# A change to a kernel

A Trainium2 kernel in raw Bass. Each change is traced through the code before it is run; then its result is given, and at the end why.

## The inputs

From the reference program:

~~~python
kernel_name = 'mk_gnn_resnorm_d1_gnn_r8_14d9f1'
_drawn_inputs = setup_inputs
def setup_inputs(seed: int=0):
    np.random.seed(seed)
    _w = jnp.asarray
    def _rec_inputs():
        import jax
        import jax.numpy as jnp
        _gk = jax.random.key(seed)
        x = -0.0006008 + 1.001 * jax.random.normal(jax.random.fold_in(_gk, 1), (6250, 256), jnp.float32)
        src = jax.random.randint(jax.random.fold_in(_gk, 2), (100000,), 0, 6250, jnp.int32)
        dst = jax.random.randint(jax.random.fold_in(_gk, 3), (100000,), 0, 6250, jnp.int32)
        _o = jnp.argsort(dst, stable=True)
        src = src[_o]
        dst = dst[_o]
        return (x, src, dst)
    x, src, dst = _rec_inputs()
    def _L0_gnn_setup():
        import jax, jax.numpy as jnp
        import numpy as np
        N_NODES = 1250
        N_EDGES = 40000
        D = 256
        key = jax.random.key(seed)
        k1, k2, k3, k4, k5 = jax.random.split(key, 5)
        x = jax.random.normal(k1, (N_NODES, D), dtype=jnp.float32)
        src = jax.random.randint(k2, (N_EDGES,), 0, N_NODES, dtype=jnp.int32)
        dst = jax.random.randint(k3, (N_EDGES,), 0, N_NODES, dtype=jnp.int32)
        s = 1.0 / np.sqrt(D)
        theta_w = jax.random.uniform(k4, (D, D), jnp.float32, -s, s)
        theta_b = jnp.zeros((D,), jnp.float32)
        phi_w = jax.random.uniform(k5, (D, D), jnp.float32, -s, s)
        phi_b = jnp.zeros((D,), jnp.float32)
        return {'x': x, 'src': src, 'dst': dst, 'theta_w': theta_w, 'theta_b': theta_b, 'phi_w': phi_w, 'phi_b': phi_b}
    _L0_gnn_all = _L0_gnn_setup()
    _L0_gnn_in = {k: v for k, v in _L0_gnn_all.items() if k in ('theta_w', 'theta_b', 'phi_w', 'phi_b')}
    del _L0_gnn_all
    return {'x': x, 'src': src, 'dst': dst, 'L0_gnn_theta_w': _L0_gnn_in['theta_w'], 'L0_gnn_theta_b': _L0_gnn_in['theta_b'], 'L0_gnn_phi_w': _L0_gnn_in['phi_w'], 'L0_gnn_phi_b': _L0_gnn_in['phi_b']}
def setup_inputs(seed=0):
    import zlib
    import numpy as np
    out = dict(_drawn_inputs(seed))
    spreads = {'L0_gnn_theta_b': (0.0, 0.1), 'L0_gnn_phi_b': (0.0, 0.1)}
    factors = {}
    for name, (base, spread) in spreads.items():
        noise = np.random.default_rng([zlib.crc32(name.encode()), seed]).standard_normal(out[name].shape)
        drawn = base * np.exp(spread * noise) if base else spread * noise
        out[name] = jnp.asarray(drawn.astype(out[name].dtype))
    for name, factor in factors.items():
        out[name] = (out[name] * factor).astype(out[name].dtype)
    return out
~~~

## The kernel

This version passes the check below. Parts that the changes do not touch are left out, as marked.

~~~python
from contextlib import ExitStack
import concourse.bass as bass
from concourse import mybir
P = 128
ALU = mybir.AluOpType
ACT = mybir.ActivationFunctionType
F32 = mybir.dt.float32
BF16 = mybir.dt.bfloat16
I32 = mybir.dt.int32
I16 = mybir.dt.int16
AX_X = mybir.AxisListType.X
FLT_MAX = 3.4028234663852886e38
EPS = 1e-5
CHUNK = 7
PARTS = (4, 3)
GROUP = 3
HELD = 6
EARLY = 51
EARLY_GROUPS = [8 + 2 * e for e in range(EARLY)]
SPLITS = 3
AT_ONCE = 4
HOT = 6
PRODUCT_SPANS = ((27, 61, 6), (61, 95, 6), (95, 123, 6), (123, 151, 6), (151, 179, 6), (179, 205, 6), (205, 231, 5))
def build(nc, x, xt, src_first, src, src_t, dst, theta_t, phi_t, theta_b, phi_b, out):
    N, D = x.shape
    NT = (N + P - 1) // P
    KC = D // P
    STEPS = src.shape[1]
    CHUNKS = NT // CHUNK
    SLOTS = HELD * GROUP
    HALF = 2 * D
    EMPTY = P * STEPS
    FAR = 1 << 20
    LAST_ROWS = N - (NT - 1) * P
    assert NT % CHUNK == 0 and CHUNKS % 2 == 1 and D % P == 0 and sum(PARTS) == CHUNK
    assert HALF < STEPS <= 2 * HALF and NT * P <= 1 << 13 and 2 * CHUNK <= SLOTS
    START = list(range(0, STEPS, GROUP))
    STOP = [min(k + GROUP, STEPS) for k in START]
    NG = len(START)
    EARLY_OF = {START[g]: e for e, g in enumerate(EARLY_GROUPS)}
    TURN_ROW_AT = {2 * e: e for e in range(EARLY)}
    TURNED_ROW_AT = {2 * e + 1: e for e in range(EARLY)}
    CONVERTED_AT = {2 * e + 3: e for e in range(EARLY)}
    PAIRS = (NT + 1) // 2
    PRODUCTS = len(PRODUCT_SPANS)
    HOT_AT = {g: [] for g in range(NG)}
    PRODUCT_OF = {}
    BATCH_GROUPS = []
    for b, (begin, stop, apart) in enumerate(PRODUCT_SPANS):
        for t in range(NT):
            HOT_AT[begin + 4 + t * (stop - begin - 4) // NT].append((b, t))
        first = stop + 6 if stop % 2 else stop + 7
        BATCH_GROUPS.append([first + apart * j for j in range(AT_ONCE)])
        for j, g in enumerate(BATCH_GROUPS[b]):
            assert START[g] not in EARLY_OF and g < NG and (b + 1 == PRODUCTS or g < PRODUCT_SPANS[b + 1][1] + 2)
            PRODUCT_OF[START[g]] = (b, j)
    SPLIT_BY = PAIRS + 2
    EVACUATE_AT = {stop: b for b, (_, stop, _) in enumerate(PRODUCT_SPANS)}
    TURN_AT = {stop + 1: b for b, (_, stop, _) in enumerate(PRODUCT_SPANS)}
    FAR_AT = {stop + 2: b for b, (_, stop, _) in enumerate(PRODUCT_SPANS)}
    SOURCES_AT = {begin - 6: b for b, (begin, _, _) in enumerate(PRODUCT_SPANS)}
    SHORT_AT = {begin: b for b, (begin, _, _) in enumerate(PRODUCT_SPANS)}
    assert SPLIT_BY <= PRODUCT_SPANS[0][0]
    MARK_AT = {4 + 4 * t: t for t in range(NT)}
    SIGN_AT = {6 + 4 * t: t for t in range(NT)}
    EDGES_AT, ENDS_AT = 4 + 4 * NT, 8 + 4 * NT
    A_FROM = PRODUCT_SPANS[-1][1] + 3
    A_AT = {A_FROM + i: [t for t in (2 * i, 2 * i + 1) if t < NT] for i in range((NT + 1) // 2)}
    X_TILES = 4
    X_AT = {112 + 8 * i: i for i in range((NT - 1) // X_TILES)}
    EMPTIED = EARLY_GROUPS[-1] + 1
    LATE = NG - 8
    KEPT = START[LATE]
    LATE_STEPS = STEPS - KEPT
    assert ENDS_AT < LATE
    assert (NT - 1) % X_TILES == 0 and EMPTIED < min(X_AT) and max(X_AT) < NG
    assert ENDS_AT < NG and max(A_AT) < NG and max(CONVERTED_AT) < LATE and max(SIGN_AT) < EDGES_AT
    GATHERED = [k for k in range(STEPS) if k not in EARLY_OF and k not in PRODUCT_OF]
    PLACE = {k: i % SLOTS for i, k in enumerate(GATHERED)}
    LANDED = 8
# ... lines 81 to 84 left out
    TAIL = [(NT - 1, 1, SLOTS - 2)]
    TAIL += [(4 * i, 4, 4 * (i % 4)) for i in range((NT - 1) // 4 - 1)]
    TAIL += [(NT - 5, 2, 12), (NT - 3, 1, 14), (NT - 2, 1, 15)]
    LAST_USER = []
    for j, (_, n, slot) in enumerate(TAIL):
        LAST_USER.append(max((i for i in range(j) if TAIL[i][2] < slot + n and slot < TAIL[i][2] + TAIL[i][1]),
                             default=None))
    NORMALISED = [sum(n for _, n, _ in TAIL[:j + 1]) for j in range(len(TAIL))]
    ON_ACT = {j: slot + n - 1 for j, (_, n, slot) in enumerate(TAIL) if n == 4}
    BY_ACT = [sum(i <= j for i in ON_ACT) for j in range(len(TAIL))]
    with ExitStack() as ctx:
        def sb(name, shape, dt=F32):
            return ctx.enter_context(nc.sbuf_tensor(name, shape, dt))
        def ps(name, shape):
            return ctx.enter_context(nc.psum_tensor(name, shape, F32))
        def sem(name):
            return ctx.enter_context(nc.semaphore(name))
        b_table = nc.dram_tensor("b_table", (NT * P, D), F32).ap()
        runmax = nc.dram_tensor("runmax", (P * STEPS + 1, D), F32).ap()
        kept_by_p = runmax[0:P * KEPT].rearrange("(p k) d -> p k d", p=P)
        late_by_p = runmax[P * KEPT:P * STEPS].rearrange("(p k) d -> p k d", p=P)
        shared = sb("shared", [P, NT * D * SPLITS // 2])
        xt_sb = shared[:, 0:2 * CHUNK * D].rearrange("p (j k n) -> p j k n", k=KC, n=P)
        split = shared[:].bitcast(BF16).rearrange("p (s t d) -> p s t d", s=SPLITS, d=D)
        a_sb = shared[:, 0:NT * D].rearrange("p (t d) -> p t d", d=D)
        xt_late = shared[:, NT * D:(NT + 2 * CHUNK) * D].rearrange("p (j k n) -> p j k n", k=KC, n=P)
        assert (NT + 2 * CHUNK) * D <= NT * D * SPLITS // 2
        work = sb("work", [P, 4 * D + max(4 * D, HOT * AT_ONCE * P // 2)])
        b_pair = work[:, 0:4 * D].rearrange("p (i j d) -> p i j d", i=2, d=D)
        rest = work[:, 4 * D:8 * D].rearrange("p (i j d) -> p i j d", i=2, d=D)
        turned = work[:, 0:KC * AT_ONCE * P].rearrange("p (k e) -> p k e", k=KC)
        hot = work[:, 4 * D:4 * D + HOT * AT_ONCE * P // 2].bitcast(BF16).rearrange("p (i e) -> p i e", i=HOT)
        assert KC * AT_ONCE * P <= 4 * D
        far = sb("far", [P, AT_ONCE, D])
        sources = sb("sources", [P, AT_ONCE, P], I32)
        short_sources = sb("short_sources", [P, 2, AT_ONCE * P], I16)
        theta_sb = sb("theta_sb", [P, KC, D])
        diff_sb = sb("diff_sb", [P, KC, D])
        bias = sb("bias", [P, D])
        bias2 = sb("bias2", [P, D])
        early = sb("early", [P, max(EARLY, NT), D])
        x_sb = early[:, 0:NT, :]
        rows = sb("rows", [P, SLOTS, D])
# ... lines 128 to 139 left out
        node = sb("node", [P, NT])
# ... lines 141 to 154 left out
        part = sb("part", [P, 1])
        ident = sb("ident", [P, P])
# ... lines 157 to 173 left out
        hist_flat = hist[:].rearrange("p u d -> p (u d)")
        dwin = hist_flat[:, 0:STEPS + 2].bitcast(I32)
        flag = hist_flat[:, 1000:1000 + STEPS]
        pos = hist_flat[:, 2000:2000 + STEPS]
        pos_i = hist_flat[:, 3000:3000 + STEPS].bitcast(I32)
        assert STEPS + 2 <= 1000 and (SLOTS - 1) * D >= 3000 + STEPS
        acc = ps("acc", [P, 4, D])
        ps_t = ps("ps_t", [P, 2, D])
        ps_b = ps("ps_b", [P, 2, D])
        ps_a = [ps("ps_a0", [P, 2, D]), ps("ps_a1", [P, 2, D])]
# ... lines 184 to 187 left out
        b_psum = [acc[:, 0, :], acc[:, 2, :], ps_t[:, 0, :], ps_b[:, 0, :], ps_a[0][:, 0, :], ps_a[1][:, 0, :],
# ... lines 189 to 198 left out
        s_bmm = sem("b_tile_in_psum")
        s_bev = sem("b_tile_evacuated")
        s_bout = [sem(f"b_chunk_written{h}") for h in range(2)]
        s_prep = sem("prep_steps")
        s_const = sem("constants_ready")
# ... lines 204 to 210 left out
        s_cbe = sem("converted_rows_copied")
# ... lines 212 to 220 left out
        s_pair = [sem(f"table_pair_loaded{i}") for i in range(2)]
        s_split1 = sem("first_parts_made")
        s_rest = sem("rests_made")
        s_split2 = sem("second_parts_made")
        s_split3 = sem("third_parts_made")
        s_sources = sem("sources_loaded")
        s_short = sem("sources_shortened")
        s_hot = sem("one_hots_made")
        s_hotused = sem("one_hots_used")
        s_prodev = sem("products_evacuated")
        s_turned = sem("products_turned")
        s_far = sem("turned_products_evacuated")
# ... lines 233 to 237 left out
        s_aev = sem("a_tile_evacuated")
# ... lines 239 to 262 left out
        def _(sp):
            by_chunk = xt.rearrange("(c j) p k n -> c p j (k n)", j=CHUNK)
            xt_flat = xt_sb.rearrange("p j k n -> p j (k n)")
            late_flat = xt_late.rearrange("p j k n -> p j (k n)")
            table = b_table.rearrange("(c j p) d -> c p j d", j=CHUNK, p=P)
            def load(c, part):
                h = c % 2
                at = slice(PARTS[0] * part, PARTS[0] + PARTS[1] * part)
                sp.dma_start(xt_flat[:, h * CHUNK + at.start:h * CHUNK + at.stop],
                             by_chunk[c][:, at]).then_inc(s_xt[h][part], 16)
            sp.dma_start(idx_first[:], src_first).then_inc(s_first, 16)
            sp.dma_start(theta_sb[:], theta_t.rearrange("(c p) d -> p c d", p=P)).then_inc(s_w, 16)
            sp.dma_start(diff_sb[:], phi_t.rearrange("(c p) d -> p c d", p=P)).then_inc(s_w, 16)
            for c in range(2):
                for part in range(2):
                    load(c, part)
            for c in range(CHUNKS):
# ... lines 280 to 285 left out
                sp.wait_ge(s_bev, (c + 1) * CHUNK)
                sp.dma_start(table[c], rows[:, h * CHUNK:(h + 1) * CHUNK, :]).then_inc(s_bout[h], 16)
            sp.wait_ge(s_none, 1)
            sp.dma_start(runmax[EMPTY:EMPTY + 1, :], none[0:1, :]).then_inc(s_noneout, 16)
            by_load = x[0:(NT - 1) * P].rearrange("(c t p) d -> c p t d", p=P, t=X_TILES)
            def load_tile(t):
                if t >= 2 * CHUNK:
                    sp.wait_ge(s_amm, t - 2 * CHUNK + 1)
                sp.dma_start(late_flat[:, t % (2 * CHUNK)],
                             xt[t].rearrange("p k n -> p (k n)")).then_inc(s_at[t % (2 * CHUNK)], 16)
            pairs = b_table.rearrange("(t p) d -> p t d", p=P)
            by_step = src_t.rearrange("(a k) e -> a k e", a=1)
            def load_pair(i):
                if i >= 2:
                    sp.wait_ge(s_rest, i - 1)
                n = min(2, NT - 2 * i)
                sp.dma_start(b_pair[:, i % 2, 0:n], pairs[:, 2 * i:2 * i + n]).then_inc(s_pair[i % 2], 16)
            sp.wait_ge(s_bout[0], 16 * (CHUNKS + 1) // 2)
            sp.wait_ge(s_bout[1], 16 * (CHUNKS // 2))
            for i in range(2):
                load_pair(i)
            for g in range(NG):
                if 1 <= g < PAIRS - 1:
                    load_pair(g + 1)
                if g in SOURCES_AT:
                    b = SOURCES_AT[g]
                    if b:
                        sp.wait_ge(s_short, b)
                    k0, apart = START[BATCH_GROUPS[b][0]], START[BATCH_GROUPS[b][1]] - START[BATCH_GROUPS[b][0]]
                    sp.dma_start(sources[:], by_step[:, k0:k0 + (AT_ONCE - 1) * apart + 1:apart, :].broadcast_to(
                        [P, AT_ONCE, P])).then_inc(s_sources, 16)
# ... lines 317 to 347 left out
        def _(pool):
            nc.gpsimd.iota(cols_i[:], pattern=[[1, P]], base=0, channel_multiplier=0).then_inc(s_iota, 1)
            nc.gpsimd.iota(part_i[:], pattern=[[1, 1]], base=0, channel_multiplier=1).then_inc(s_iota, 1)
            nc.gpsimd.iota(pos_i, pattern=[[1, STEPS]], base=0, channel_multiplier=0).then_inc(s_iota, 1)
            pool.wait_ge(s_first, 16)
            for e in range(EARLY):
                pool.indirect_dma_start(
                    out=early[:, e, :], out_offset=None, in_=x,
                    in_offset=bass.IndirectOffsetOnAxis(ap=idx_first[:, e:e + 1], axis=0)
                ).then_inc(s_xrows, 16)
            pool.wait_ge(s_idx, 16)
            pool.wait_ge(s_bout[0], 16 * (CHUNKS + 1) // 2)
            pool.wait_ge(s_bout[1], 16 * (CHUNKS // 2))
            for g in range(NG):
                these = [k for k in range(START[g], STOP[g]) if k in PLACE]
                last = GATHERED.index(these[-1])
                if last >= SLOTS:
                    pool.wait_ge(s_fold, GATHERED[last - SLOTS] + 1)
                for k in these:
                    pool.indirect_dma_start(
                        out=rows[:, PLACE[k], :], out_offset=None, in_=b_table,
                        in_offset=bass.IndirectOffsetOnAxis(ap=idx[:, k:k + 1], axis=0)
                    ).then_inc(s_got[g % LANDED] if k < STEPS - 1 else s_got_end, 16)
            for i in range(HELD):
                pool.wait_ge(s_hout[i], 16 * len(range(i, LATE, HELD)))
            pool.indirect_dma_start(
                out=fix[:], out_offset=None, in_=runmax[0:P * KEPT],
                in_offset=bass.IndirectOffsetOnAxis(ap=fix_row[:], axis=0),
                bounds_check=P * KEPT - 1, oob_is_err=False).then_inc(s_fixin, 16)
            pool.wait_ge(s_ends, 1)
            pool.wait_ge(s_noneout, 16)
            for i in range(HELD):
                pool.wait_ge(s_hout[i], 16 * len(range(i, NG, HELD)))
            pool.wait_ge(s_fixed, 1)
            pool.indirect_dma_start(
                out=runmax, out_offset=bass.IndirectOffsetOnAxis(ap=fix_row[:], axis=0), in_=late_max[:],
                in_offset=None, bounds_check=P * STEPS - 1, oob_is_err=False).then_inc(s_fixout, 16)
            pool.wait_ge(s_fixout, 16)
            for j, (t, n, slot) in enumerate(TAIL):
                if LAST_USER[j] is not None:
                    pool.wait_ge(s_taken, LAST_USER[j] + 1)
                for i in range(n):
                    pool.indirect_dma_start(
                        out=rows[:, slot + i, :], out_offset=None, in_=runmax,
                        in_offset=bass.IndirectOffsetOnAxis(ap=end_row[:, t + i:t + i + 1], axis=0)
                    ).then_inc(s_max[j], 16)
        @block.scalar
        def _(act):
# ... lines 396 to 399 left out
            for t in range(NT):
                c, j = divmod(t, CHUNK)
                if j == 0 and c >= 2:
                    act.wait_ge(s_bout[c % 2], 16 * (c // 2))
                act.wait_ge(s_bmm, t + 1)
                nc.scalar.copy(rows[:, c % 2 * CHUNK + j, :], b_psum[j]).then_inc(s_bev, 1)
            act.wait_ge(s_const, 1)
            act.wait_ge(s_xrows, 16 * EARLY)
            for g in range(NG):
                if 2 <= g < PAIRS + 2:
                    i = g - 2
                    n = min(2, NT - 2 * i)
                    act.wait_ge(s_rest, i + 1)
                    nc.scalar.copy(split[:, 1, 2 * i:2 * i + n, :], rest[:, i % 2, 0:n]).then_inc(s_split2, 1)
                if g < PAIRS:
                    n = min(2, NT - 2 * g)
                    act.wait_ge(s_pair[g % 2], 16 * (g // 2 + 1))
                    nc.scalar.copy(split[:, 0, 2 * g:2 * g + n, :], b_pair[:, g % 2, 0:n]).then_inc(s_split1, 1)
# ... lines 418 to 437 left out
                if g in SHORT_AT:
                    b = SHORT_AT[g]
                    act.wait_ge(s_sources, 16 * (b + 1))
                    if b >= 2:
                        act.wait_ge(s_hot, NT * (b - 1))
                    nc.scalar.copy(short_sources[:, b % 2, :],
                                   sources[:].rearrange("p k e -> p (k e)")).then_inc(s_short, 1)
                if g in EVACUATE_AT:
                    b = EVACUATE_AT[g]
                    act.wait_ge(s_hotused, NT * (b + 1))
                    if b:
                        act.wait_ge(s_turned, b)
                    for k in range(KC):
                        nc.scalar.copy(turned[:, k, :],
                                       ps_a[k][:].rearrange("p j d -> p (j d)")).then_inc(s_prodev, 1)
                if g in FAR_AT:
                    b = FAR_AT[g]
                    act.wait_ge(s_turned, b + 1)
                    if b:
                        act.wait_ge(s_fold, START[BATCH_GROUPS[b - 1][-1]] + 1)
                    for k in range(2):
                        nc.scalar.copy(far[:, 2 * k:2 * k + 2, :], ps_a[k][:]).then_inc(s_far, 1)
            for i in range(HELD):
                act.wait_ge(s_hout[i], 16 * len(range(i, NG, HELD)))
            def normalise(j):
                _, n, slot = TAIL[j]
                act.wait_ge(s_scale, j + 1)
                for i in range(slot, slot + n):
                    nc.scalar.activation(hist[:, i, :], hist[:, i, :], ACT.Identity, scale=rstd[:, i:i + 1],
                                         bias=shift[:, i:i + 1]).then_inc(s_norm, 1)
# ... lines 468 to 488 left out
        def _(pe):
# ... lines 490 to 505 left out
            pe.wait_ge(s_xrows, 16 * EARLY)
            for g in range(NG):
                if g in TURN_ROW_AT:
# ... lines 509 to 511 left out
                    for k in range(KC):
# ... lines 513 to 533 left out
                for b, t in HOT_AT[g]:
                    i = b * NT + t
                    if i == 0:
                        pe.wait_ge(s_split1, PAIRS)
                        pe.wait_ge(s_split2, PAIRS)
                        pe.wait_ge(s_split3, PAIRS)
                    if t == 0 and b:
                        pe.wait_ge(s_far, 2 * b)
                    pe.wait_ge(s_hot, i + 1)
                    for k in range(KC):
                        for part in range(SPLITS):
                            mm = pe.matmul(ps_a[k][:].rearrange("p j d -> p (j d)"),
                                           split[:, part, t, k * P:(k + 1) * P], hot[:, i % HOT, :],
                                           start=(t == 0 and part == 0), stop=(t == NT - 1 and part == SPLITS - 1))
                    mm.then_inc(s_hotused, 1)
                if g in TURN_AT:
                    b = TURN_AT[g]
                    pe.wait_ge(s_prodev, KC * (b + 1))
                    for j in range(AT_ONCE):
                        for k in range(KC):
                            mm = pe.transpose(ps_a[j // 2][:, j % 2, k * P:(k + 1) * P],
                                              turned[:, k, j * P:(j + 1) * P], ident[:])
# ... lines 556 to 582 left out
        def _(dve):
            prep = [0]
            def then(ins):
                prep[0] += 1
                ins.then_inc(s_prep, 1)
                dve.wait_ge(s_prep, prep[0])
# ... lines 589 to 647 left out
            dve.wait_ge(s_const, 1)
# ... lines 649 to 652 left out
            def row_at(k):
                if k in PRODUCT_OF:
                    return far[:, PRODUCT_OF[k][1], :]
                return rows[:, PLACE[k], :] if k in PLACE else early[:, EARLY_OF[k], :]
            former = none[:]
            for g in range(NG):
# ... lines 659 to 686 left out
                if 2 <= g < PAIRS + 2:
                    i = g - 2
                    n = min(2, NT - 2 * i)
                    dve.wait_ge(s_split2, i + 1)
                    nc.vector.tensor_tensor(split[:, 2, 2 * i:2 * i + n, :], rest[:, i % 2, 0:n],
                                            split[:, 1, 2 * i:2 * i + n, :], ALU.subtract).then_inc(s_split3, 1)
                if 1 <= g < PAIRS + 1:
                    i = g - 1
                    n = min(2, NT - 2 * i)
                    dve.wait_ge(s_split1, i + 1)
                    if i >= 2:
                        dve.wait_ge(s_split3, i - 1)
                    nc.vector.tensor_tensor(rest[:, i % 2, 0:n], b_pair[:, i % 2, 0:n],
                                            split[:, 0, 2 * i:2 * i + n, :], ALU.subtract).then_inc(s_rest, 1)
                for b, t in HOT_AT[g]:
                    i = b * NT + t
                    dve.wait_ge(s_short, b + 1)
                    if i >= HOT:
                        dve.wait_ge(s_hotused, i - HOT + 1)
                    elif i == 0:
                        dve.wait_ge(s_split3, PAIRS)
                    nc.vector.tensor_scalar(hot[:, i % HOT, :], short_sources[:, b % 2, :], node[:, t:t + 1], None,
                                            ALU.is_equal).then_inc(s_hot, 1)
# ... lines 710 to 741 left out
                for t in A_AT.get(g, []):
                    dve.wait_ge(s_amm, t + 1)
                    nc.vector.tensor_tensor(a_sb[:, t, :], ps_a[t % 2][:, 0, :], bias[:], ALU.add).then_inc(s_aev, 1)
# ... lines 745 to 759 left out
            def step(ins):
                done[0] += 1
                ins.then_inc(s_o, 1)
                return done[0]
            def deviations(j):
                _, n, slot = TAIL[j]
                dve.wait_ge(s_sd, j + 1)
                return step(nc.vector.reciprocal(rstd[:, slot:slot + n], sd[:, slot:slot + n]))
            def scales(j, inverted):
                _, n, slot = TAIL[j]
                these = slice(slot, slot + n)
                dve.wait_ge(s_o, inverted)
                if j in ON_ACT:
                    dve.wait_ge(s_mean, BY_ACT[j])
                nc.vector.scalar_tensor_tensor(shift[:, these], meanvar[:, these, 0], -1.0, rstd[:, these],
                                               ALU.mult, ALU.mult).then_inc(s_scale, 1)
# ... lines 776 to 807 left out
_INS = ["x", "xt", "src_first", "src", "src_t", "dst", "theta_t", "phi_t", "theta_b", "phi_b"]
def kernel(x, src, dst, L0_gnn_theta_w, L0_gnn_theta_b, L0_gnn_phi_w, L0_gnn_phi_b):
# ... lines 810 to 814 left out
    tiles = (n + P - 1) // P
# ... lines 816 to 835 left out
    for name in _INS:
        a = np.ascontiguousarray(arrays[name])
        ins[f"in_{name}"] = a
        args.append(nc.dram_tensor(f"in_{name}", a.shape, mybir.dt.from_np(a.dtype), kind="ExternalInput").ap())
    out = nc.dram_tensor("out", (n, d), F32, kind="ExternalOutput").ap()
# ... lines 841 to 844 left out
~~~

## The check

Each version is built for the chip and then run in the instruction-level simulator with its race detector on. The run must end, and the outputs must be finite and agree with the reference within bounds. A version can fail by a data race, a semaphore race, a deadlock, NaN or inf, wrong values, a read of memory that it has not written, or a refusal by the build. The simulator fills memory that was never written with NaN and refuses most reads of bytes that still belong to an earlier tile.

## Change 1, to the kernel above

~~~diff
--- before.py
+++ after.py
@@ -16,11 +16,15 @@
 GROUP = 3
 HELD = 6
 EARLY = 51
-EARLY_GROUPS = [8 + 2 * e for e in range(EARLY)]
+EARLY_GROUPS = [8 + 4 * e for e in range(EARLY)]
 SPLITS = 3
 AT_ONCE = 4
 HOT = 6
-PRODUCT_SPANS = ((27, 61, 6), (61, 95, 6), (95, 123, 6), (123, 151, 6), (151, 179, 6), (179, 205, 6), (205, 231, 5))
+PRODUCTS = 9
+HEAD = 10
+PACE = ((208, 1.84), (400, 2.3))
+APART = 4
+A_ROUND = 2
 def build(nc, x, xt, src_first, src, src_t, dst, theta_t, phi_t, theta_b, phi_b, out):
     N, D = x.shape
     NT = (N + P - 1) // P
@@ -38,42 +42,50 @@
     STOP = [min(k + GROUP, STEPS) for k in START]
     NG = len(START)
     EARLY_OF = {START[g]: e for e, g in enumerate(EARLY_GROUPS)}
-    TURN_ROW_AT = {2 * e: e for e in range(EARLY)}
-    TURNED_ROW_AT = {2 * e + 1: e for e in range(EARLY)}
-    CONVERTED_AT = {2 * e + 3: e for e in range(EARLY)}
-    PAIRS = (NT + 1) // 2
-    PRODUCTS = len(PRODUCT_SPANS)
+    TURN_ROW_AT = {4 * e + 1: e for e in range(EARLY)}
+    TURNED_ROW_AT = {4 * e + 2: e for e in range(EARLY)}
+    CONVERTED_AT = {4 * e + 4: e for e in range(EARLY)}
+    UNITS = 2 * CHUNKS
     HOT_AT = {g: [] for g in range(NG)}
+    HOT_GROUP = [0] * HEAD
+    made = 0.0
+    for g in range(NG):
+        made += next(pace for stop, pace in PACE if g < stop)
+        while HEAD + made >= len(HOT_GROUP) + 1 and len(HOT_GROUP) < PRODUCTS * NT:
+            HOT_AT[g].append(divmod(len(HOT_GROUP), NT))
+            HOT_GROUP.append(g)
+    FIRST_HOT = [HOT_GROUP[b * NT] for b in range(PRODUCTS)]
+    LAST_HOT = [HOT_GROUP[b * NT + NT - 1] for b in range(PRODUCTS)]
     PRODUCT_OF = {}
     BATCH_GROUPS = []
-    for b, (begin, stop, apart) in enumerate(PRODUCT_SPANS):
-        for t in range(NT):
-            HOT_AT[begin + 4 + t * (stop - begin - 4) // NT].append((b, t))
-        first = stop + 6 if stop % 2 else stop + 7
-        BATCH_GROUPS.append([first + apart * j for j in range(AT_ONCE)])
+    for b in range(PRODUCTS):
+        first = LAST_HOT[b] + 6 + LAST_HOT[b] % 2 + 1
+        first -= 1 - first % 2
+        BATCH_GROUPS.append([first + APART * j if b + 1 < PRODUCTS else first + 2 * j for j in range(AT_ONCE)])
         for j, g in enumerate(BATCH_GROUPS[b]):
-            assert START[g] not in EARLY_OF and g < NG and (b + 1 == PRODUCTS or g < PRODUCT_SPANS[b + 1][1] + 2)
+            assert START[g] not in EARLY_OF and g < NG - 8
             PRODUCT_OF[START[g]] = (b, j)
-    SPLIT_BY = PAIRS + 2
-    EVACUATE_AT = {stop: b for b, (_, stop, _) in enumerate(PRODUCT_SPANS)}
-    TURN_AT = {stop + 1: b for b, (_, stop, _) in enumerate(PRODUCT_SPANS)}
-    FAR_AT = {stop + 2: b for b, (_, stop, _) in enumerate(PRODUCT_SPANS)}
-    SOURCES_AT = {begin - 6: b for b, (begin, _, _) in enumerate(PRODUCT_SPANS)}
-    SHORT_AT = {begin: b for b, (begin, _, _) in enumerate(PRODUCT_SPANS)}
-    assert SPLIT_BY <= PRODUCT_SPANS[0][0]
+        assert b == 0 or LAST_HOT[b] + 2 > BATCH_GROUPS[b - 1][-1]
+    assert len(HOT_GROUP) == PRODUCTS * NT
+    EVACUATE_AT = {g: b for b, g in enumerate(LAST_HOT)}
+    TURN_AT = {g + 1 + 2 * half: (b, half) for b, g in enumerate(LAST_HOT) for half in range(2)}
+    FAR_AT = {g + 2 + 2 * half: (b, half) for b, g in enumerate(LAST_HOT) for half in range(2)}
+    SOURCES_AT = {FIRST_HOT[b] - 8: b for b in range(1, PRODUCTS)}
+    SHORT_AT = {FIRST_HOT[b] - 3: b for b in range(1, PRODUCTS)}
+    assert min(SOURCES_AT) >= 0
     MARK_AT = {4 + 4 * t: t for t in range(NT)}
     SIGN_AT = {6 + 4 * t: t for t in range(NT)}
     EDGES_AT, ENDS_AT = 4 + 4 * NT, 8 + 4 * NT
-    A_FROM = PRODUCT_SPANS[-1][1] + 3
-    A_AT = {A_FROM + i: [t for t in (2 * i, 2 * i + 1) if t < NT] for i in range((NT + 1) // 2)}
+    A_FROM = LAST_HOT[-1] + 5
+    A_AT = {A_FROM + i: list(range(A_ROUND * i, min(A_ROUND * (i + 1), NT))) for i in range(-(-NT // A_ROUND))}
     X_TILES = 4
-    X_AT = {112 + 8 * i: i for i in range((NT - 1) // X_TILES)}
+    X_AT = {EARLY_GROUPS[X_TILES * (i + 1) - 1] + 2: i for i in range((NT - 1) // X_TILES)}
     EMPTIED = EARLY_GROUPS[-1] + 1
     LATE = NG - 8
     KEPT = START[LATE]
     LATE_STEPS = STEPS - KEPT
     assert ENDS_AT < LATE
-    assert (NT - 1) % X_TILES == 0 and EMPTIED < min(X_AT) and max(X_AT) < NG
+    assert (NT - 1) % X_TILES == 0 and EMPTIED < NG and max(X_AT) < NG
     assert ENDS_AT < NG and max(A_AT) < NG and max(CONVERTED_AT) < LATE and max(SIGN_AT) < EDGES_AT
     GATHERED = [k for k in range(STEPS) if k not in EARLY_OF and k not in PRODUCT_OF]
     PLACE = {k: i % SLOTS for i, k in enumerate(GATHERED)}
@@ -92,6 +104,12 @@
     NORMALISED = [sum(n for _, n, _ in TAIL[:j + 1]) for j in range(len(TAIL))]
     ON_ACT = {j: slot + n - 1 for j, (_, n, slot) in enumerate(TAIL) if n == 4}
     BY_ACT = [sum(i <= j for i in ON_ACT) for j in range(len(TAIL))]
+    def unit(u):
+        c, part = divmod(u, 2)
+        at = range(PARTS[0] * part, PARTS[0] + PARTS[1] * part)
+        return slice(c * CHUNK + at.start, c * CHUNK + at.stop), slice(c % 2 * CHUNK + at.start, c % 2 * CHUNK + at.stop)
+    def banks(b):
+        return -b % 3, (1 - b) % 3
     with ExitStack() as ctx:
         def sb(name, shape, dt=F32):
             return ctx.enter_context(nc.sbuf_tensor(name, shape, dt))
@@ -104,20 +122,19 @@
         kept_by_p = runmax[0:P * KEPT].rearrange("(p k) d -> p k d", p=P)
         late_by_p = runmax[P * KEPT:P * STEPS].rearrange("(p k) d -> p k d", p=P)
         shared = sb("shared", [P, NT * D * SPLITS // 2])
-        xt_sb = shared[:, 0:2 * CHUNK * D].rearrange("p (j k n) -> p j k n", k=KC, n=P)
         split = shared[:].bitcast(BF16).rearrange("p (s t d) -> p s t d", s=SPLITS, d=D)
         a_sb = shared[:, 0:NT * D].rearrange("p (t d) -> p t d", d=D)
         xt_late = shared[:, NT * D:(NT + 2 * CHUNK) * D].rearrange("p (j k n) -> p j k n", k=KC, n=P)
         assert (NT + 2 * CHUNK) * D <= NT * D * SPLITS // 2
         work = sb("work", [P, 4 * D + max(4 * D, HOT * AT_ONCE * P // 2)])
-        b_pair = work[:, 0:4 * D].rearrange("p (i j d) -> p i j d", i=2, d=D)
-        rest = work[:, 4 * D:8 * D].rearrange("p (i j d) -> p i j d", i=2, d=D)
+        rest = work[:, 0:2 * PARTS[0] * D].rearrange("p (i j d) -> p i j d", i=2, d=D)
         turned = work[:, 0:KC * AT_ONCE * P].rearrange("p (k e) -> p k e", k=KC)
         hot = work[:, 4 * D:4 * D + HOT * AT_ONCE * P // 2].bitcast(BF16).rearrange("p (i e) -> p i e", i=HOT)
         assert KC * AT_ONCE * P <= 4 * D
-        far = sb("far", [P, AT_ONCE, D])
-        sources = sb("sources", [P, AT_ONCE, P], I32)
-        short_sources = sb("short_sources", [P, 2, AT_ONCE * P], I16)
+        batch = sb("batch", [P, AT_ONCE * (D + 2 * P)])
+        far = batch[:, 0:AT_ONCE * D].rearrange("p (k d) -> p k d", d=D)
+        sources = batch[:, AT_ONCE * D:AT_ONCE * (D + P)].bitcast(I32).rearrange("p (k e) -> p k e", e=P)
+        short_sources = batch[:, AT_ONCE * (D + P):AT_ONCE * (D + 2 * P)].bitcast(I16).rearrange("p (i e) -> p i e", i=2)
         theta_sb = sb("theta_sb", [P, KC, D])
         diff_sb = sb("diff_sb", [P, KC, D])
         bias = sb("bias", [P, D])
@@ -172,20 +189,25 @@
         shift = sb("shift", [P, SLOTS])
         squares = sb("squares", [P, SLOTS])
         hist_flat = hist[:].rearrange("p u d -> p (u d)")
-        dwin = hist_flat[:, 0:STEPS + 2].bitcast(I32)
-        flag = hist_flat[:, 1000:1000 + STEPS]
-        pos = hist_flat[:, 2000:2000 + STEPS]
-        pos_i = hist_flat[:, 3000:3000 + STEPS].bitcast(I32)
-        assert STEPS + 2 <= 1000 and (SLOTS - 1) * D >= 3000 + STEPS
+        rows_flat = rows[:].rearrange("p u d -> p (u d)")
+        early_flat = early[:].rearrange("p e d -> p (e d)")
+        xt_sb = hist_flat[:, 0:2 * CHUNK * D].rearrange("p (j k n) -> p j k n", k=KC, n=P)
+        dwin = batch[:, 0:STEPS + 2].bitcast(I32)
+        flag = batch[:, 1000:1000 + STEPS]
+        pos = rows_flat[:, 2 * CHUNK * D:2 * CHUNK * D + STEPS]
+        UNTOUCHED = EARLY - -(-STEPS // D)
+        pos_i = early_flat[:, UNTOUCHED * D:UNTOUCHED * D + STEPS].bitcast(I32)
+        assert STEPS + 2 <= 1000 and 1000 + STEPS <= AT_ONCE * (D + 2 * P)
+        assert 2 * CHUNK * D + STEPS <= SLOTS * D and UNTOUCHED * D + STEPS <= EARLY * D
         acc = ps("acc", [P, 4, D])
-        ps_t = ps("ps_t", [P, 2, D])
-        ps_b = ps("ps_b", [P, 2, D])
-        ps_a = [ps("ps_a0", [P, 2, D]), ps("ps_a1", [P, 2, D])]
+        ps_rows = ps("ps_rows", [P, 2, D])
+        ps_t, ps_b = ps_rows[:, 0:1, :], ps_rows[:, 1:2, :]
+        ps_a = [ps(f"ps_a{i}", [P, 2, D]) for i in range(3)]
         ps_d = ps("ps_d", [P, 4, D])
         dst_rows = ps_d[:].rearrange("p j d -> p (j d)")
         rows_of_nodes = dst_rows[:, 4 * D - NT:4 * D]
         assert STEPS <= 4 * D - NT
-        b_psum = [acc[:, 0, :], acc[:, 2, :], ps_t[:, 0, :], ps_b[:, 0, :], ps_a[0][:, 0, :], ps_a[1][:, 0, :],
+        b_psum = [acc[:, 0, :], acc[:, 2, :], ps_t[:, 0, :], ps_a[0][:, 0, :], ps_a[1][:, 0, :], ps_a[2][:, 0, :],
                   ps_d[:, 0, :]]
         assert len(b_psum) == CHUNK
         s_w = sem("weights_loaded")
@@ -218,7 +240,6 @@
         s_rowof = sem("rows_of_nodes_marked")
         s_dstrow = sem("dst_rows_of_nodes_in_psum")
         s_inrow = sem("edges_compared_in_row")
-        s_pair = [sem(f"table_pair_loaded{i}") for i in range(2)]
         s_split1 = sem("first_parts_made")
         s_rest = sem("rests_made")
         s_split2 = sem("second_parts_made")
@@ -262,6 +283,7 @@
         @block.sync
         def _(sp):
             by_chunk = xt.rearrange("(c j) p k n -> c p j (k n)", j=CHUNK)
+            by_step = src_t.rearrange("(a k) e -> a k e", a=1)
             xt_flat = xt_sb.rearrange("p j k n -> p j (k n)")
             late_flat = xt_late.rearrange("p j k n -> p j (k n)")
             table = b_table.rearrange("(c j p) d -> c p j d", j=CHUNK, p=P)
@@ -270,6 +292,10 @@
                 at = slice(PARTS[0] * part, PARTS[0] + PARTS[1] * part)
                 sp.dma_start(xt_flat[:, h * CHUNK + at.start:h * CHUNK + at.stop],
                              by_chunk[c][:, at]).then_inc(s_xt[h][part], 16)
+            def load_sources(b):
+                k0, apart = START[BATCH_GROUPS[b][0]], START[BATCH_GROUPS[b][1]] - START[BATCH_GROUPS[b][0]]
+                sp.dma_start(sources, by_step[:, k0:k0 + (AT_ONCE - 1) * apart + 1:apart, :].broadcast_to(
+                    [P, AT_ONCE, P])).then_inc(s_sources, 16)
             sp.dma_start(idx_first[:], src_first).then_inc(s_first, 16)
             sp.dma_start(theta_sb[:], theta_t.rearrange("(c p) d -> p c d", p=P)).then_inc(s_w, 16)
             sp.dma_start(diff_sb[:], phi_t.rearrange("(c p) d -> p c d", p=P)).then_inc(s_w, 16)
@@ -285,6 +311,9 @@
                     load(c + 2, 1)
                 sp.wait_ge(s_bev, (c + 1) * CHUNK)
                 sp.dma_start(table[c], rows[:, h * CHUNK:(h + 1) * CHUNK, :]).then_inc(s_bout[h], 16)
+                if c == 3:
+                    sp.wait_ge(s_const, 1)
+                    load_sources(0)
             sp.wait_ge(s_none, 1)
             sp.dma_start(runmax[EMPTY:EMPTY + 1, :], none[0:1, :]).then_inc(s_noneout, 16)
             by_load = x[0:(NT - 1) * P].rearrange("(c t p) d -> c p t d", p=P, t=X_TILES)
@@ -293,27 +322,10 @@
                     sp.wait_ge(s_amm, t - 2 * CHUNK + 1)
                 sp.dma_start(late_flat[:, t % (2 * CHUNK)],
                              xt[t].rearrange("p k n -> p (k n)")).then_inc(s_at[t % (2 * CHUNK)], 16)
-            pairs = b_table.rearrange("(t p) d -> p t d", p=P)
-            by_step = src_t.rearrange("(a k) e -> a k e", a=1)
-            def load_pair(i):
-                if i >= 2:
-                    sp.wait_ge(s_rest, i - 1)
-                n = min(2, NT - 2 * i)
-                sp.dma_start(b_pair[:, i % 2, 0:n], pairs[:, 2 * i:2 * i + n]).then_inc(s_pair[i % 2], 16)
-            sp.wait_ge(s_bout[0], 16 * (CHUNKS + 1) // 2)
-            sp.wait_ge(s_bout[1], 16 * (CHUNKS // 2))
-            for i in range(2):
-                load_pair(i)
             for g in range(NG):
-                if 1 <= g < PAIRS - 1:
-                    load_pair(g + 1)
                 if g in SOURCES_AT:
-                    b = SOURCES_AT[g]
-                    if b:
-                        sp.wait_ge(s_short, b)
-                    k0, apart = START[BATCH_GROUPS[b][0]], START[BATCH_GROUPS[b][1]] - START[BATCH_GROUPS[b][0]]
-                    sp.dma_start(sources[:], by_step[:, k0:k0 + (AT_ONCE - 1) * apart + 1:apart, :].broadcast_to(
-                        [P, AT_ONCE, P])).then_inc(s_sources, 16)
+                    sp.wait_ge(s_short, SOURCES_AT[g])
+                    load_sources(SOURCES_AT[g])
                 if g == A_FROM - 2:
                     sp.wait_ge(s_hotused, PRODUCTS * NT)
                     for t in range(2 * CHUNK):
@@ -351,6 +363,8 @@
             nc.gpsimd.iota(pos_i, pattern=[[1, STEPS]], base=0, channel_multiplier=0).then_inc(s_iota, 1)
             pool.wait_ge(s_first, 16)
             for e in range(EARLY):
+                if e == UNTOUCHED:
+                    pool.wait_ge(s_const, 1)
                 pool.indirect_dma_start(
                     out=early[:, e, :], out_offset=None, in_=x,
                     in_offset=bass.IndirectOffsetOnAxis(ap=idx_first[:, e:e + 1], axis=0)
@@ -397,24 +411,34 @@
             act.dma_start(idx[:], src).then_inc(s_idx, 16)
             act.dma_start(bias[:], theta_b.rearrange("(a d) -> a d", a=1).broadcast_to([P, D])).then_inc(s_bias, 16)
             act.dma_start(bias2[:], phi_b.rearrange("(a d) -> a d", a=1).broadcast_to([P, D])).then_inc(s_bias, 16)
-            for t in range(NT):
-                c, j = divmod(t, CHUNK)
-                if j == 0 and c >= 2:
+            def second_part(u):
+                tiles, _ = unit(u)
+                n = tiles.stop - tiles.start
+                act.wait_ge(s_rest, u + 1)
+                nc.scalar.copy(split[:, 1, tiles, :], rest[:, u % 2, 0:n, :]).then_inc(s_split2, 1)
+            for u in range(UNITS):
+                c, part = divmod(u, 2)
+                tiles, places = unit(u)
+                if c >= 2:
                     act.wait_ge(s_bout[c % 2], 16 * (c // 2))
-                act.wait_ge(s_bmm, t + 1)
-                nc.scalar.copy(rows[:, c % 2 * CHUNK + j, :], b_psum[j]).then_inc(s_bev, 1)
+                    act.wait_ge(s_rest, u - 3)
+                for t in range(tiles.start, tiles.stop):
+                    act.wait_ge(s_bmm, t + 1)
+                    nc.scalar.copy(rows[:, places.start + t - tiles.start, :], b_psum[t % CHUNK]).then_inc(s_bev, 1)
+                act.wait_ge(s_bev, tiles.stop)
+                nc.scalar.copy(split[:, 0, tiles, :], rows[:, places, :]).then_inc(s_split1, 1)
+                if u:
+                    second_part(u - 1)
+            second_part(UNITS - 1)
+            def shorten(b):
+                act.wait_ge(s_sources, 16 * (b + 1))
+                if b >= 2:
+                    act.wait_ge(s_hot, NT * (b - 1))
+                nc.scalar.copy(short_sources[:, b % 2, :], sources.rearrange("p k e -> p (k e)")).then_inc(s_short, 1)
+            shorten(0)
             act.wait_ge(s_const, 1)
             act.wait_ge(s_xrows, 16 * EARLY)
             for g in range(NG):
-                if 2 <= g < PAIRS + 2:
-                    i = g - 2
-                    n = min(2, NT - 2 * i)
-                    act.wait_ge(s_rest, i + 1)
-                    nc.scalar.copy(split[:, 1, 2 * i:2 * i + n, :], rest[:, i % 2, 0:n]).then_inc(s_split2, 1)
-                if g < PAIRS:
-                    n = min(2, NT - 2 * g)
-                    act.wait_ge(s_pair[g % 2], 16 * (g // 2 + 1))
-                    nc.scalar.copy(split[:, 0, 2 * g:2 * g + n, :], b_pair[:, g % 2, 0:n]).then_inc(s_split1, 1)
                 if g in CONVERTED_AT:
                     e = CONVERTED_AT[g]
                     act.wait_ge(s_cb, e + 1)
@@ -436,27 +460,21 @@
                     nc.scalar.activation(dst_rows[:, 0:STEPS], dst_rows[:, 0:STEPS], ACT.Sign, bias=node_up[:, t:t + 1],
                                          scale=-1.0, accum_out=in_row[:, t:t + 1]).then_inc(s_inrow, 1)
                 if g in SHORT_AT:
-                    b = SHORT_AT[g]
-                    act.wait_ge(s_sources, 16 * (b + 1))
-                    if b >= 2:
-                        act.wait_ge(s_hot, NT * (b - 1))
-                    nc.scalar.copy(short_sources[:, b % 2, :],
-                                   sources[:].rearrange("p k e -> p (k e)")).then_inc(s_short, 1)
+                    shorten(SHORT_AT[g])
                 if g in EVACUATE_AT:
                     b = EVACUATE_AT[g]
                     act.wait_ge(s_hotused, NT * (b + 1))
                     if b:
-                        act.wait_ge(s_turned, b)
+                        act.wait_ge(s_turned, 2 * b)
                     for k in range(KC):
                         nc.scalar.copy(turned[:, k, :],
-                                       ps_a[k][:].rearrange("p j d -> p (j d)")).then_inc(s_prodev, 1)
+                                       ps_a[banks(b)[k]][:].rearrange("p j d -> p (j d)")).then_inc(s_prodev, 1)
                 if g in FAR_AT:
-                    b = FAR_AT[g]
-                    act.wait_ge(s_turned, b + 1)
+                    b, half = FAR_AT[g]
+                    act.wait_ge(s_turned, 2 * b + half + 1)
                     if b:
                         act.wait_ge(s_fold, START[BATCH_GROUPS[b - 1][-1]] + 1)
-                    for k in range(2):
-                        nc.scalar.copy(far[:, 2 * k:2 * k + 2, :], ps_a[k][:]).then_inc(s_far, 1)
+                    nc.scalar.copy(far[:, 2 * half:2 * half + 2, :], ps_a[banks(b)[1]][:]).then_inc(s_far, 1)
             for i in range(HELD):
                 act.wait_ge(s_hout[i], 16 * len(range(i, NG, HELD)))
             def normalise(j):
@@ -503,6 +521,25 @@
             pe.wait_ge(s_const, 1)
             pe.matmul(ps_b[:, 0, 0:P], ones[:], diag[:], start=True, stop=True).then_inc(s_flags, 1)
             pe.wait_ge(s_const, 2)
+            def select(b, t):
+                i = b * NT + t
+                if i == 0:
+                    pe.wait_ge(s_split1, UNITS)
+                    pe.wait_ge(s_split2, UNITS)
+                    pe.wait_ge(s_split3, UNITS)
+                pe.wait_ge(s_hot, i + 1)
+                for k in range(KC):
+                    if t == 0 and k == 0 and b >= 2:
+                        pe.wait_ge(s_far, 2 * b - 2)
+                    if t == 0 and k == 1 and b:
+                        pe.wait_ge(s_prodev, KC * b - 1)
+                    for part in range(SPLITS):
+                        mm = pe.matmul(ps_a[banks(b)[k]][:].rearrange("p j d -> p (j d)"),
+                                       split[:, part, t, k * P:(k + 1) * P], hot[:, i % HOT, :],
+                                       start=(t == 0 and part == 0), stop=(t == NT - 1 and part == SPLITS - 1))
+                mm.then_inc(s_hotused, 1)
+            for t in range(HEAD):
+                select(0, t)
             pe.wait_ge(s_xrows, 16 * EARLY)
             for g in range(NG):
                 if g in TURN_ROW_AT:
@@ -532,27 +569,16 @@
                     pe.matmul(rows_of_nodes[:, t:t + 1], row_of[:], p_col[:], start=True,
                               stop=True).then_inc(s_dstrow, 1)
                 for b, t in HOT_AT[g]:
-                    i = b * NT + t
-                    if i == 0:
-                        pe.wait_ge(s_split1, PAIRS)
-                        pe.wait_ge(s_split2, PAIRS)
-                        pe.wait_ge(s_split3, PAIRS)
-                    if t == 0 and b:
-                        pe.wait_ge(s_far, 2 * b)
-                    pe.wait_ge(s_hot, i + 1)
-                    for k in range(KC):
-                        for part in range(SPLITS):
-                            mm = pe.matmul(ps_a[k][:].rearrange("p j d -> p (j d)"),
-                                           split[:, part, t, k * P:(k + 1) * P], hot[:, i % HOT, :],
-                                           start=(t == 0 and part == 0), stop=(t == NT - 1 and part == SPLITS - 1))
-                    mm.then_inc(s_hotused, 1)
+                    select(b, t)
                 if g in TURN_AT:
-                    b = TURN_AT[g]
+                    b, half = TURN_AT[g]
                     pe.wait_ge(s_prodev, KC * (b + 1))
-                    for j in range(AT_ONCE):
+                    if half:
+                        pe.wait_ge(s_far, 2 * b + 1)
+                    for j in range(2):
                         for k in range(KC):
-                            mm = pe.transpose(ps_a[j // 2][:, j % 2, k * P:(k + 1) * P],
-                                              turned[:, k, j * P:(j + 1) * P], ident[:])
+                            mm = pe.transpose(ps_a[banks(b)[1]][:, j, k * P:(k + 1) * P],
+                                              turned[:, k, (2 * half + j) * P:(2 * half + j + 1) * P], ident[:])
                     mm.then_inc(s_turned, 1)
                 if g == EDGES_AT:
                     pe.wait_ge(s_edges, 1)
@@ -645,11 +671,38 @@
             then(nc.vector.tensor_scalar(diag[:], ident[:], small[:, 1:2], None, ALU.mult))
             dve.wait_ge(s_bias, 32)
             nc.vector.tensor_tensor(bias[:], bias[:], bias2[:], ALU.add).then_inc(s_const, 1)
+            def third_part(u):
+                tiles, _ = unit(u)
+                n = tiles.stop - tiles.start
+                dve.wait_ge(s_split2, u + 1)
+                nc.vector.scalar_tensor_tensor(split[:, 2, tiles, :], split[:, 1, tiles, :], -1.0, rest[:, u % 2, 0:n, :],
+                                               ALU.mult, ALU.add).then_inc(s_split3, 1)
+            for u in range(UNITS):
+                tiles, places = unit(u)
+                dve.wait_ge(s_split1, u + 1)
+                if u >= 2:
+                    dve.wait_ge(s_split3, u - 1)
+                nc.vector.scalar_tensor_tensor(rest[:, u % 2, 0:tiles.stop - tiles.start, :], split[:, 0, tiles, :], -1.0,
+                                               rows[:, places, :], ALU.mult, ALU.add).then_inc(s_rest, 1)
+                if u:
+                    third_part(u - 1)
+            third_part(UNITS - 1)
             dve.wait_ge(s_const, 1)
             dve.wait_ge(s_flags, 1)
             then(nc.vector.tensor_scalar(carry_on[:], ps_b[:, 0, 0:P], -2.0, 1.0, ALU.mult, ALU.add))
             nc.vector.tensor_scalar(carry_on[:], carry_on[:], FLT_MAX, None, ALU.mult).then_inc(s_const, 1)
             dve.wait_ge(s_none, 1)
+            def mark_sources(b, t):
+                i = b * NT + t
+                dve.wait_ge(s_short, b + 1)
+                if i >= HOT:
+                    dve.wait_ge(s_hotused, i - HOT + 1)
+                elif i == 0:
+                    dve.wait_ge(s_split3, UNITS)
+                nc.vector.tensor_scalar(hot[:, i % HOT, :], short_sources[:, b % 2, :], node[:, t:t + 1], None,
+                                        ALU.is_equal).then_inc(s_hot, 1)
+            for t in range(HEAD):
+                mark_sources(0, t)
             def row_at(k):
                 if k in PRODUCT_OF:
                     return far[:, PRODUCT_OF[k][1], :]
@@ -684,29 +737,8 @@
                             dve.wait_ge(s_late, i)
                         nc.vector.scalar_tensor_tensor(late_max[:], new, is_fix[:, i:i + 1], late_max[:], ALU.min,
                                                        ALU.max).then_inc(s_late, 1)
-                if 2 <= g < PAIRS + 2:
-                    i = g - 2
-                    n = min(2, NT - 2 * i)
-                    dve.wait_ge(s_split2, i + 1)
-                    nc.vector.tensor_tensor(split[:, 2, 2 * i:2 * i + n, :], rest[:, i % 2, 0:n],
-                                            split[:, 1, 2 * i:2 * i + n, :], ALU.subtract).then_inc(s_split3, 1)
-                if 1 <= g < PAIRS + 1:
-                    i = g - 1
-                    n = min(2, NT - 2 * i)
-                    dve.wait_ge(s_split1, i + 1)
-                    if i >= 2:
-                        dve.wait_ge(s_split3, i - 1)
-                    nc.vector.tensor_tensor(rest[:, i % 2, 0:n], b_pair[:, i % 2, 0:n],
-                                            split[:, 0, 2 * i:2 * i + n, :], ALU.subtract).then_inc(s_rest, 1)
                 for b, t in HOT_AT[g]:
-                    i = b * NT + t
-                    dve.wait_ge(s_short, b + 1)
-                    if i >= HOT:
-                        dve.wait_ge(s_hotused, i - HOT + 1)
-                    elif i == 0:
-                        dve.wait_ge(s_split3, PAIRS)
-                    nc.vector.tensor_scalar(hot[:, i % HOT, :], short_sources[:, b % 2, :], node[:, t:t + 1], None,
-                                            ALU.is_equal).then_inc(s_hot, 1)
+                    mark_sources(b, t)
                 if g in MARK_AT:
                     t = MARK_AT[g]
                     nc.vector.tensor_scalar(reached[:], cols_b[:], first_node[:, t:t + 1], None,
@@ -741,7 +773,8 @@
                     nc.vector.memset(x_sb[96:P, NT - 1, :], 0.0).then_inc(s_pad, 1)
                 for t in A_AT.get(g, []):
                     dve.wait_ge(s_amm, t + 1)
-                    nc.vector.tensor_tensor(a_sb[:, t, :], ps_a[t % 2][:, 0, :], bias[:], ALU.add).then_inc(s_aev, 1)
+                    nc.vector.scalar_tensor_tensor(a_sb[:, t, :], ps_a[t % 2][:, 0, :], 1.0, bias[:], ALU.mult,
+                                                   ALU.add).then_inc(s_aev, 1)
             dve.wait_ge(s_fold, STEPS)
             dve.wait_ge(s_late, LATE_STEPS - 1)
             nc.vector.scalar_tensor_tensor(late_max[:], former, is_fix[:, LATE_STEPS - 1:LATE_STEPS], late_max[:],
~~~

### Trace

1. The diff, hunk by hunk.
- Constants: EARLY_GROUPS stride 4; PRODUCT_SPANS replaced by PRODUCTS, HEAD, PACE, APART.
- Schedule: HOT_AT, BATCH_GROUPS, EVACUATE/TURN/FAR/SOURCES/SHORT maps, X_AT, A_AT; one assert relaxed.
- Helpers `unit(u)` and `banks(b)`.
- SBUF: `b_pair` gone, `rest` widened to 2x4 tiles, far/sources/short_sources in `batch`, xt_sb in `hist`, dwin/flag in `batch`, pos in `rows`, pos_i in `early`.
- PSUM: ps_t and ps_b share `ps_rows`; ps_a has three banks.
- SP: `load_sources(0)` after c == 3; the pair loads go.
- Pool: one wait on s_const at e == UNTOUCHED.
- ACT: evacuation by units, first and second split parts made there, `shorten(0)`.
- PE: `select`, a head of 10, half turns.
- DVE: rests and third parts from `rows`, a head of 10; the A evacuation opcode changes.

2. Schedule. NT = 49, KC = 2, CHUNKS = 7, UNITS = 14. For 100000 edges STEPS is taken as 782 and NG = 261. An item i enters when 10 + made >= i + 1. LAST_HOT = 21, 47, 74, 101, 127, 154, 180, 207, 228. FIRST_HOT[1] = 21, FIRST_HOT[2] = 48, FIRST_HOT[8] = 208. BATCH_GROUPS[0] = 29, 33, 37, 41; [7] = 215..227; [8] = 235, 237, 239, 241, below 253. All are odd while the early groups are even. The tightest of the asserts on the batches is 228 + 2 > 227. The asserts hold and 441 items are placed.

3. Space. far 4 KiB, sources 2 KiB and short_sources 2 KiB become one `batch` of 2048 floats, 8 KiB. Nothing grows. PSUM: acc 2 banks, ps_rows 1, ps_a 3, ps_d 2, in all 8.

4. Do the three rotating banks collide? banks(0) = (0, 1), banks(1) = (2, 0), banks(2) = (1, 2). Product b's second bank is b-1's first; `pe.wait_ge(s_prodev, KC * b - 1)` gives 1 for b = 1, the first evacuation copy. Product 2's first bank is 1, holding product 0's turns; `s_far >= 2 * b - 2` gives 2, both halves. For b = 8 it is 14, batches 0 to 6. Turn half 1 waits `s_far >= 2 * b + 1`, so the half 0 copy has left the bank. The rotation is sound.

5. Can group 21 lock up? PE issues select(0,48), then select(1,0), whose k = 1 part waits for s_prodev 1. ACT's evacuation waits for s_hotused 49, which select(0,48) gives. DVE's mark of (1,0) needs s_short 2, from ACT at group 18, with sources asked for by SP at group 13. No circle here. In the head, mark_sources(0,6) needs s_hotused 1, and PE's head selects precede its s_xrows wait, so that moves as well.

6. Scratch regions. dwin fills batch 0:784 and flag 1000:1782, over sources at 1024. SP waits s_const 1 before load_sources(0), behind the DVE prep chain. pos_i lies in early from 47*256; Pool waits s_const before gather 47. pos fills rows_flat 3584:4366, outside the 14 chunk tiles, and Pool's later gathers follow that same wait. The printed waits cover these; the prep body is left out.

7. xt_sb in `hist`: the first fold that writes hist runs on DVE after DVE has waited s_split1 14, which follows s_bev 49 and so every B matmul. Closed. `rest` (work 0:2048) overlaps hot (from 1024): `dve.wait_ge(s_split3, UNITS)` precedes the first hot, and each s_split3 step followed s_split2, so ACT's reads of rest are over.

8. `rows` has new readers. ACT does `nc.scalar.copy(split[:, 0, tiles, :], rows[:, places, :])` and DVE reads `rows[:, places, :]` to make rest. Who overwrites these tiles? First ACT itself, at unit u over unit u-4. It waits `s_rest >= u - 3`: unit 4 waits 1, unit 13 waits 10. That is exactly the needed count, and ACT's own earlier split copy feeds that rest. Reuse inside the chunk loop is ordered.

9. The second overwriter is Pool. After the last chunk it waits s_idx 16, s_bout[0] 64 and s_bout[1] 48, then group 0 gathers k = 0, 1, 2 into PLACE 0, 1, 2. `if last >= SLOTS` is false for groups 0 to 5, so no s_fold wait applies to slots 0 to 17. What stands between those gathers and the reads of the last chunk?

10. Chunk 6 is units 12 and 13, tiles 42..45 in slots 0..3 and 46..48 in slots 4..6. s_bout[0] reaches 64 once SP's `sp.wait_ge(s_bev, 49)` has passed and the table store has landed. The 49th s_bev comes from ACT's evacuation of tile 48 in unit 13. Before that evacuation ACT ran second_part(11) at the end of unit 12, which waited s_rest 12. So s_bout implies rests 0..11, and slots 7..13 of chunk 5 are safe.

11. Rest 12 reads slots 0..3. The wait for s_rest 13 is in second_part(12), issued after the split copy of unit 13, hence after s_bev 49. Rest 13 and the split copy of unit 13 (slots 4..6) also come after s_bev 49, or are unrelated to it. The s_bout counts therefore say nothing about them.

12. Could another Pool wait cover it? s_first, s_idx and s_const 1 are the others before group 0. `nc.vector.tensor_tensor(bias...)...then_inc(s_const, 1)` stands before DVE's rest loop, so s_const 1 predates every rest. Pool's body is printed whole, and the diff adds only the UNTOUCHED wait. The three DMAs of group 0 write slots 0, 1, 2 while DVE's rest 12 may still read them; group 1 writes slots 3, 4, 5, against rests 12 and 13 and ACT's copy. In the version before, the only accesses to those tiles were ACT's evacuation and SP's store, both covered by s_bout. The b_pair loads took their data from the DRAM table instead. The DMA page of the Trainium skill makes the completion semaphore the ordering a kernel author has for DMAs; here the store's semaphore covers the store's reading, not rests 12 and 13. This is an unordered write after read.

13. Does the usual timing hide it? The store of 7 tiles takes some microseconds, and the rests likely finish sooner, so values would likely be right. A detector that judges by ordering would still report it.

14. Remaining places. ps_t and ps_b now share a bank: a PE write to one half beside an ACT read of the other would be a bank conflict, and the PSUM page of the Trainium skill says different addresses in one bank and quadrant still collide. The turn schedule moves to 4e+1, 4e+2, 4e+4, which separates the stages by group, but the PE waits there are left out. X_AT becomes 22, 38, ..., 198, loading early tiles 4i..4i+3, last folded at group 20 + 16i; the SP lines that wait are left out. The DVE scalar_tensor_tensor forms take two tensor inputs; the A one reads one PSUM and one SBUF tensor, within the limit of one from PSUM.

15. Weighing. Product rotation, scratch aliasing and chunk reuse close by printed waits. The final reuse of rows slots 0..6 by Pool's gathers has no edge from the last rests or from the last split copy, whatever the schedule. The possible shared-bank conflict falls in the same class. The forecast is a data race on `rows`, found early, at the first gathers; the chance of a pass is that a hidden edge orders the pair.

Verdict before the run: it fails with a data race (chance of passing: 22 in 100).

### Result

The version failed with a data race.

~~~text
RaceCondition: Single-core race (core 0)
WRITE(rows) without proper synchronization with prior op READ(rows) which is DVE instruction #72, but this WRITE is only synchronized with DVE instructions through #70. The current op is SDMA packets on SWDGE queue 0 (qPoolDynamic) engines 0,1,2,3,4,5,6,7,8,9,10,11,12,13,14,15 (#51 on engine 0).
Prior Instruction I-9387 : DVE TensorScalarPtr wait:S[third_parts_made]>=11 out=[dt.float32@work_set:[[2560, 128], [1, 1024]]] in=[dt.bfloat16@shared_set+10752:[[37632, 128], [1, 1024]], -1, dt.float32@rows_set:[[4608, 128], [1, 1024]]] op0=AluOpType.mult reverse0=False op1=AluOpType.add reverse1=False apply_transpose=False is_tensor_scalar_addr=False is_scalar_tensor_tensor=True is_tensor_tensor_scan=False negate_second_output=False  update:S[rests_made]++1
Current Instruction I-944 :  PL DMACopy out=[dt.float32@rows_set:[[4608, 128], [1, 256]]] in=[dt.float32@b_table_set:[[256, 6272], [1, 256]], dt.int32@idx_set:[[782, 128], [1, 1]], R[Pool_last_index_942]] queue=qPoolDynamic mode=Copy oob_is_err=True cce_op=AluOpType.bypass single_packet=False ant_dge_precooked=False  update:S[rows_gathered0]+=16
~~~

## Trying a fix

Steps 9 to 12 found it: I-9387, DVE #72 waiting `third_parts_made` >= 11, is rest 12 reading rows slots 0..3; gather I-944 writes `rows` knowing DVE only through #70, rest 11. Pool must wait for all `UNITS` rests, which also cover ACT's split copies.

~~~diff
--- before.py
+++ after.py
@@ -371,4 +371,5 @@
                 ).then_inc(s_xrows, 16)
             pool.wait_ge(s_idx, 16)
+            pool.wait_ge(s_rest, UNITS)
             pool.wait_ge(s_bout[0], 16 * (CHUNKS + 1) // 2)
             pool.wait_ge(s_bout[1], 16 * (CHUNKS // 2))
~~~

Rest 13 waits for `s_split1` 14, so 14 rests order every DVE and ACT read of `rows` before the gathers. The rest loop needs only the early gathers, which precede this wait, so no circle arises, and `s_rest` never exceeds 14. The risk left is a second fault: `ps_t` and `ps_b` share a bank and the waits between their users are left out, as are the `early` reload waits. Chance of passing: 77 in 100.

The patched version failed with a data race.

~~~text
PsumBankConflict: PSUM bank conflict (core 0): PE WRITE(ps_rows) and the earlier Activation READ(ps_rows) both use PSUM bank 2, partitions 0-31, and nothing orders them: the earlier instruction is Activation instruction #88 and engine PE is only synchronized with Activation instructions through #86. Two engines may not access one 2048-byte PSUM bank within the same 32-partition quadrant at the same time, reads included and whether or not their bytes overlap (here partitions 0-127 on Activation and 0-127 on PE): the bank is one single-ported RAM per partition and the hardware does not arbitrate. On trn2 the NEFF runs to completion and NRT reports TRAINIUM_NC_ERROR_TYPE_PSUM_COLLISION (NRT_EXEC_COMPLETED_WITH_ERR, code 1004), a colliding read can return corrupted data and a colliding Activation or DVE write is mostly dropped; measured for every pairing of a PE write, an Activation read or write and a DVE read or write in one block, clean across quadrants and across banks. Order the two with a semaphore wait, or put them on different banks. (neuron-cc's scheduler fences such pairs, in a
~~~

### A second try, on top of the first

The first try cured the race on `rows`; a second fault it hid now shows. The printed message, cut at its end, has PE writing `ps_rows` while ordered only behind Activation #86, and Activation #88 reading that bank. `ps_t` and `ps_b` had a bank each; `ps_t, ps_b = ps_rows[:, 0:1, :], ps_rows[:, 1:2, :]` put them on one. Row e turns at group 4e + 1 and its converted row is copied at ACT's group 4e + 4; the next turn comes at PE's group 4e + 5. The engines' group numbers order nothing. The pair is likely that turn and that copy. The turn must wait for the former row's copy, counted by `s_cbe`, likely one per row. All 8 banks are taken, so separating them would undo the third product bank.

~~~diff
--- before.py
+++ after.py
@@ -545,4 +545,6 @@
             for g in range(NG):
                 if g in TURN_ROW_AT:
+                    if TURN_ROW_AT[g]:
+                        pe.wait_ge(s_cbe, TURN_ROW_AT[g])
                     e = TURN_ROW_AT[g]
                     if e:
~~~

Turn e now follows e copied rows, the last copied at ACT's group 4e, before PE's group 4e + 1; no printed ACT wait up to there needs that turn, so no circle appears. The copy of row e comes after the wait, so its increment is safe. Risks: a copy that counts twice on `s_cbe`, another user of the shared bank near groups 200 to 204, or an `early` reload race in left-out lines. Chance of passing: 68 in 100.

The patched version passed the check.

The pass, on a version not run on a chip, confirms that both waits suffice together; `s_cbe` for row copies was a guess at left-out lines, and that the message's pair is a turn and a row copy is inferred, since the message as printed shows neither instruction. Both faults are cured. Group 0's gathers lose their overlap with rest 13, and each turn its overlap with the former row's copy. The first try's "needs only the early gathers" is wrong: the rest loop's printed waits are for `s_split1`, `s_split2` and `s_split3`.

## Why change 1 failed

Engines are ordered with one another, and with DMAs, by semaphores, and a wait covers only what precedes the increments it counts. Before the change the rests came from `b_pair`, reloaded from DRAM; only ACT's writes and SP's store touched the reused `rows` tiles, and `s_bout` covered both.

The second fault has its own rule, from the PSUM page of the Trainium skill: two engines may not access one bank in the same quadrant at the same time, even at different addresses. Before the change `ps_t` and `ps_b` were separate tensors in separate banks, so turning the next row needed no order against reads of the other tensor. Once they share a bank, it does.

Both hazards exist on a chip too; no version was run on one.

The trace in hindsight. Steps 9 to 12 decided the first fault, and the result confirms that no hidden edge orders that pair. The schedule numbers, the bank rotation and the `s_rest` counts recompute as written. Step 14's doubt about `ps_t` and `ps_b` sharing a bank, which rested on left-out PE waits, was settled by the first try: with the `rows` race gone, the bank conflict showed. Step 14's remark that the new schedule separates the stages by group names no ordering, since group numbers alone do not hold PE behind ACT; the patched version supplies the order through `s_cbe`. Its doubt about the `early` reloads is answered only by the pass. Step 13's view that timing would usually hide the race is not run. Step 1 has the third parts made from `rows`; the code makes them from `split` and `rest`, and of the two only the rests read `rows`.

To carry over. When a new reader is added to a staging buffer that a later DMA reuses, trace the DMA's waits back and count whether they include that reader's last units, not only the old store's completion. When two PSUM tensors are merged into one bank, order every two accesses to that bank by different engines in one quadrant, reads included, whichever half they touch.
